# A change to a kernel

A Trainium2 kernel in raw Bass. Each change is traced through the code before it is run; then its result is given, and at the end why.

## The inputs

From the reference program:

~~~python
kernel_name = 'mk_prb_d1_jaxref_r4_3f738c'
~~~

The reference program's inputs, by name, type and shape:

~~~text
L0_attn_hidden_states: float32 [2, 1024, 1024]
L0_attn_q_weight: float32 [1024, 1024]
L0_attn_q_scale: float32 [1024]
L0_attn_k_weight: float32 [256, 1024]
L0_attn_k_scale: float32 [256]
L0_attn_v_weight: float32 [256, 1024]
L0_attn_v_scale: float32 [256]
L0_attn_o_weight: float32 [1024, 1024]
L0_attn_o_scale: float32 [1024]
L0_ffn_gate_w: int32 [1024, 3584]
L0_ffn_gate_z: int32 [8, 3584]
L0_ffn_gate_s: float32 [8, 3584]
L0_ffn_up_w: int32 [1024, 3584]
L0_ffn_up_z: int32 [8, 3584]
L0_ffn_up_s: float32 [8, 3584]
L0_ffn_down_w: int32 [3584, 1024]
L0_ffn_down_z: int32 [28, 1024]
L0_ffn_down_s: float32 [28, 1024]
~~~

## The kernel

This version passes the check below. Parts that the changes do not touch are left out, as marked.

~~~python
import concourse.bass as bass
from concourse import mybir
from contextlib import ExitStack
P = 128
T, H = 2048, 1024
S = 1024
KT = H // P
I = 3584
IT = I // P
PAIRS = IT // 2
D = 32
FQ, FK = 8, 2
NC = T // 512
NX = T // P
EPS = 1e-5
FMAX = 3.4028234663852886e38
XS = 256.0
QB = 4096.0
MU = 16384.0
UNITS, STEPS = 32, 512
LEAD = 27
PIECES = 6 * IT
HALVES = 2
RING = 4
FLOOR = 2.0 ** -60
RMAX = bass.bass_isa.ReduceOp.max
def round_of(u, kt):
    return 8 * u + kt
def duo_of(u, j, hp):
    return 8 * u + 2 * j + hp
GU_VISITS = 8 * IT
DN_VISITS = 2 * 2 * IT
HALF_VISITS = GU_VISITS + DN_VISITS
TURNS = (1, 2)
def gu_visit(hf, t, g):
    return HALF_VISITS * hf + 16 * (t // 2) + 2 * g + t % 2
def dn_visit(hf, oh, it, s):
    return HALF_VISITS * hf + GU_VISITS + 2 * IT * oh + 2 * it + s
DN_BLOCKS = 2 * (IT // 4)
HALF_BLOCKS = IT + DN_BLOCKS
def gu_block(hf, t):
    return HALF_BLOCKS * hf + t
def dn_block(hf, oh, q):
    return HALF_BLOCKS * hf + IT + (IT // 4) * oh + q
def block_visit(k):
    hf, j = k // HALF_BLOCKS, k % HALF_BLOCKS
    if j < IT:
        return gu_visit(hf, j, KT - 1)
    oh, q = (j - IT) // (IT // 4), (j - IT) % (IT // 4)
    return dn_visit(hf, oh, 4 * q + 3, 1)
class Tally:
    def __init__(self, sem):
        self.sem, self.base, self.n = sem, 0, 0
    def inc(self, ins):
        self.n += 1
        return ins.then_inc(self.sem, 1)
    def value(self):
        return self.base + self.n
    def enter(self, start, i, per):
        self.base, self.n = start + i * per, 0
    def leave(self, total):
        self.base, self.n = 0, total
def layer_kernel(nc, x, wq, sq, wk, sk, wv, sv, wo, so, gw, gz, gs, uw, uz, us, dw, dz, ds, out, zscr, wscr, yscr, kscr, vscr, rscr):
    f32, f16, i32 = mybir.dt.float32, mybir.dt.float16, mybir.dt.int32
    ALU = mybir.AluOpType
    ACT = mybir.ActivationFunctionType
    AX = mybir.AxisListType.X
    add, sub, mult, amin, amax, iseq = ALU.add, ALU.subtract, ALU.mult, ALU.min, ALU.max, ALU.is_equal
    ctx = ExitStack()
    with ctx:
        def sb(name, shape, dt=f32):
            return ctx.enter_context(nc.sbuf_tensor(name, shape, dt))
        def sem(name):
            return ctx.enter_context(nc.semaphore(name))
# ... lines 75 to 77 left out
        zone_b = zone[:, 64 * 256:139 * 256]
        def view(zone, kb, words, dt=f32):
            v = zone[:, kb * 256:kb * 256 + words]
            return v if dt == f32 else v.bitcast(dt)
        xs = view(zone_a, 0, 16384).rearrange("p (n c) -> p n c", n=NX)
        znat = view(zone_b, 12, 3072, i32)[0:IT, :]
        zf16 = view(zone_b, 24, 1536, f16)[0:IT, :]
        bn = view(zone_b, 30, NX * 12).rearrange("p (n c) -> p n c", n=NX)
# ... lines 86 to 92 left out
        rv2 = view(zone_b, 64, 1024).rearrange("p (n c) -> p n c", n=2)
        fin = view(zone_b, 68, 512, i32)
        qz = view(zone_a, 0, 16384, f16).rearrange("p (g h c) -> p g h c", g=16, h=2)
        vz = view(zone_b, 0, 4096).rearrange("p (g k d) -> p g k d", g=16, k=8)
        kz = view(zone_b, 16, 4096, f16).rearrange("p (n h c) -> p n h c", n=4, h=2)
        prob = view(zone_b, 0, 8192).rearrange("p (n c) -> p n c", n=8)
        qst = view(zone_b, 32, 3072, f16).rearrange("p (n h c) -> p n h c", n=3, h=4)
        kst = view(zone_b, 44, 1024, f16).rearrange("p (n c) -> p n c", n=2)
        vst = view(zone_b, 48, 512).rearrange("p (n k d) -> p n k d", n=2, k=8)
        num = view(zone_b, 56, 1024).rearrange("p (n c) -> p n c", n=2)
        den = view(zone_b, 60, 1024).rearrange("p (n c) -> p n c", n=2)
        duo = [view(zone_b, kb, 1024) for kb in (52, 64, 68)]
        wst = view(zone_b, 72, 512, i32)
        zone_d = zone_b[:, 74 * 256:75 * 256]
        mxs = zone_d[:, 0:64].rearrange("p (n h c) -> p n h c", n=2, h=2)
        mhl = zone_d[:, 64:80].bitcast(f16)
        ones = zone_d[:, 80:112]
        dcp = zone_d[:, 112:144].rearrange("p (n c) -> p n c", n=2)
        woT = view(zone_b, 32, 4096, f16).rearrange("p (k c) -> p k c", k=KT)
        woraw = view(zone_b, 48, 2048).rearrange("p (n c) -> p n c", n=2)
        wosg = view(zone_b, 64, 1024, f16).rearrange("p (n c) -> p n c", n=2)
        yo2 = view(zone_b, 64, 1024).rearrange("p (n c) -> p n c", n=2)
        fino = view(zone_b, 68, 1024, i32).rearrange("p (n c) -> p n c", n=2)
        ro = view(zone_b, 0, 2048).rearrange("p (n c) -> p n c", n=4)
        snat_g = view(zone_b, 0, 1024)[0:IT, :].rearrange("t (g c) -> t g c", g=KT)
# ... lines 118 to 122 left out
        def x_half(hf):
            return xT[:, hf].rearrange("p h k t -> p (h k t)").bitcast(f32)
        def sums(hf, oh):
            return x_half(hf)[:, 4096 * oh:4096 * oh + 4096].rearrange("p (o c) -> p o c", o=4)
        def rows(hf, n):
            if hf == 0:
                return view(zone, 96 + 8 * (n % 2), 2048).rearrange("p (b c) -> p b c", b=4)
            return x_half(0)[:, 2048 * n:2048 * n + 2048].rearrange("p (b c) -> p b c", b=4)
        id32 = sb("id32", [P, P])
        id16 = sb("id16", [P, P], f16)
        zone_c = sb("zone_c", [P, 736])
        zst = zone_c[:, 0:512].bitcast(f16).rearrange("p (n c) -> p n c", n=2)
        mrow = zone_c[:, 512:640].bitcast(f16).rearrange("p (n c) -> p n c", n=2)
        tab = zone_c[:, 0:IT * 16].rearrange("p (t m g) -> p t m g", t=IT, m=2)
# ... lines 137 to 139 left out
        def cols(a, n):
            return sm[:, a:a + n]
# ... lines 142 to 149 left out
        dinv = view(zone_b, 14, 224).rearrange("p (t o) -> p t o", t=IT)
        few = view(zone_b, 15, 448, i32)
        flo = view(zone_b, 17, 64)
        own = view(zone_b, 18, 64)
        ps = ctx.enter_context(nc.psum_tensor("ps", [P, 8, 512], f32))
        def bank16(b):
            return ps[:, b, :].bitcast(f16)
        names = """x_in0 x_in1 x_in2 x_in3 w_in0 w_in1 par_in snat_in znat_in z_out ident sgn_done abs_done wT_pe wT_out
            stat_ok std_ok norm_ok xc_ok xp_ok h_ok l_ok xh_pe xl_pe xh_out xl_out snat_pe z_ok pmx_ok pmr_ok
            cm_ok cmr_ok fac_ok chain
            qkv_pe y_ok r_ok h2_ok lq_ok vr_ok v_pe v_out
            kv_out q_in0 q_in1 q_in2 m_in0 m_in1 m_in2 k_in0 k_in1 v_in0 v_in1 const_ok
            s_pe max_ok mhl_ok m_pe mrow_ok st_pe exp_ok pv_pe dn_pe sum_ok ev_ok evd_ok
            dc_in0 dc_in1 rc_ok rs_out rb_in0 rb_in1 mu_ok oh_ok ol_ok
            piece_in sub_ok wz_out0 wz_out1 wgu_in0 wgu_in1 wd_in evb_ok
            wo_in0 wo_in1 wosgn_ok woabs_ok woT_pe woT_out co_ok o_pe yo_ok ro_ok acc_ok
            y_out0 y_out1 y_out2 y_out3 wr_in0 wr_in1 wr_in2 wr_in3
            first_pe second_pe act_ok dve_ok hi_ok lo_ok add_ok y_in0 y_in1 y_in2 y_in3 xr_in0 xr_in1 turn_pe turn_ok out_ok""".split()
        s = {n: sem(n) for n in names}
        WSRC = [(wq, i * P) for i in range(FQ)] + [(wk, i * P) for i in range(FK)] + [(wv, i * P) for i in range(FK)]
        NW = len(WSRC)
        QKV = [10, 11] + list(range(10))
        block = ctx.enter_context(nc.Block())
        @block.sync
        def _(sp):
            w_sem = [s["w_in0"], s["w_in1"]]
            def load_x(bt):
                for i in range(4 * bt, 4 * bt + 4):
                    b, r0 = i // 8, (i % 8) * P
                    sp.dma_start(xs[:, i, :], x[b, r0:r0 + P, :]).then_inc(s[f"x_in{bt}"], 16)
            def load_w(k):
                if k >= 2:
                    sp.wait_ge(s["sgn_done"], k - 1)
                    sp.wait_ge(s["abs_done"], k - 1)
                src, w0 = WSRC[k]
                sp.dma_start(wraw[:, k % 2, :], src[w0:w0 + P, :]).then_inc(w_sem[k % 2], 16)
            load_x(0)
            load_w(0)
# ... lines 188 to 206 left out
            def load_q(u):
                g, c0, buf = u // 2, 512 * (u % 2), u % 3
                for part, to in ((0, 0), (1, 32), (0, 64)):
                    for h in range(4):
                        sp.dma_start(qst[to:to + 32, buf, h, :], qz[32 * h:32 * h + 32, g, part, c0:c0 + 512]
                                     ).then_inc(s[f"q_in{buf}"], 16)
            def load_k(g):
                for part, to in ((0, 0), (0, 32), (1, 64)):
                    sp.dma_start(kst[to:to + 32, g % 2, :], kscr[g // 4, part, 32 * (g % 4):32 * (g % 4) + 32, :]
                                 ).then_inc(s[f"k_in{g % 2}"], 16)
            def load_v(g):
                sp.dma_start(vst[:, g % 2, :, :].rearrange("p k d -> p (k d)"), vscr[g, :, :]).then_inc(s[f"v_in{g % 2}"], 16)
            def load_m(u):
                sp.wait_ge(s["mrow_ok"], u + 1)
                for part in range(2):
                    sp.dma_start(qst[96 + part:97 + part, u % 3, :, :].rearrange("a h (q c) -> a (h q) c", q=4),
                                 mrow[16 * part:16 * part + 16, u % 2, :]).then_inc(s[f"m_in{u % 3}"], 16)
            def store_kv(b):
                sp.dma_start(kscr[2 * b:2 * b + 2].rearrange("n h p c -> p n h c"), kz[:, 2 * b:2 * b + 2, :, :]
                             ).then_inc(s["kv_out"], 16)
                sp.dma_start(vscr[8 * b:8 * b + 8].rearrange("g p c -> p g c"),
                             vz[:, 8 * b:8 * b + 8, :, :].rearrange("p g k d -> p g (k d)")).then_inc(s["kv_out"], 16)
            def compact_sums(u):
                sp.wait_ge(s["evd_ok"], u + 1)
                for h in range(4):
                    sp.dma_start(dcp[32 * h:32 * h + 32, u % 2, :],
                                 den[32 * h:32 * h + 1, u % 2, :].rearrange("a (j i) -> a j i", i=16)
                                 ).then_inc(s[f"dc_in{u % 2}"], 16)
            def store_inverse(u):
                sp.wait_ge(s["rc_ok"], u + 1)
                sp.dma_start(rscr[u, :].rearrange("(p i) -> p i", i=16), dcp[:, u % 2, :]).then_inc(s["rs_out"], 16)
            def spread_inverse(u):
                sp.wait_ge(s["rs_out"], 16 * (u + 1))
                for h in range(4):
                    sp.dma_start(den[32 * h:32 * h + 32, u % 2, :], rscr[u, 512 * h:512 * h + 512].partition_broadcast(32)
                                 ).then_inc(s[f"rb_in{u % 2}"], 16)
# ... lines 243 to 251 left out
            load_v(0)
            load_q(2)
            load_k(1)
            sp.wait_ge(s["lq_ok"], 40 + 1)
            sp.wait_ge(s["h2_ok"], 40)
            sp.wait_ge(s["v_out"], 8)
            store_kv(1)
            load_m(0)
            def load_piece(p):
                t, m, j = p // 6, p % 6 // 2, p % 2
                if m < 2:
                    src = (gw, uw)[m].rearrange("(g p) i -> p g i", p=P)[:, 4 * j:4 * j + 4, t * P:(t + 1) * P]
                    dst = wst.rearrange("p (g c) -> p g c", g=4)
                else:
                    src, dst = dw[t * P:(t + 1) * P, j * 512:(j + 1) * 512], wst
                sp.dma_start(dst, src).then_inc(s["piece_in"], 16)
                sp.dma_start(zst[:, j, :], zscr[t, m, j * 512:(j + 1) * 512].partition_broadcast(P)
                             ).then_inc(s["piece_in"], 16)
            def store_piece(p):
                t, m, j = p // 6, p % 6 // 2, p % 2
                sp.dma_start(wscr[t, m, :, j * 512:(j + 1) * 512], zst[:, j, :]).then_inc(s[f"wz_out{j}"], 16)
            def next_piece(p):
                sp.wait_ge(s["sub_ok"], p + 1)
                if p + 1 < PIECES:
                    if p >= 1:
                        sp.wait_ge(s[f"wz_out{(p + 1) % 2}"], 16 * ((p + 1) // 2))
                    load_piece(p + 1)
                store_piece(p)
            sp.wait_ge(s["z_out"], 16)
            load_piece(0)
            for e in range(STEPS):
                u, k = e // 16, e % 16
                if e % 3 == 0 and e // 3 < PIECES:
                    next_piece(e // 3)
                if u % 2 == 0 and k == 2 and u + 2 < UNITS:
                    if u:
                        sp.wait_ge(s["pv_pe"], round_of(u, 0))
                    load_v(u // 2 + 1)
                if k == 5 and u:
                    compact_sums(u - 1)
                if k == 7 and u + 1 < UNITS:
                    load_m(u + 1)
                if k == 11 and u:
                    store_inverse(u - 1)
                if k == 13 and u:
                    spread_inverse(u - 1)
                if k == 14 and u + 3 < UNITS:
                    sp.wait_ge(s["st_pe"], 16 * u + 16)
                    load_q(u + 3)
                    if u % 2 == 1:
                        if u == 11:
                            sp.wait_ge(s["kv_out"], 64)
                        load_k(u // 2 + 2)
            compact_sums(UNITS - 1)
            sp.wait_ge(s["pv_pe"], 8 * UNITS)
            sp.wait_ge(s["dn_pe"], 4 * UNITS)
            sp.wait_ge(s["sub_ok"], PIECES)
            sp.dma_start(snat_g, gs.rearrange("g (t c) -> t g c", c=P)).then_inc(s["snat_in"], 16)
            sp.dma_start(snat_u, us.rearrange("g (t c) -> t g c", c=P)).then_inc(s["snat_in"], 16)
            sp.dma_start(snat_d, ds).then_inc(s["snat_in"], 16)
            wo_sem = [s["wo_in0"], s["wo_in1"]]
            for i in range(FQ):
                if i == 2:
                    store_inverse(UNITS - 1)
                    spread_inverse(UNITS - 1)
                if i >= 2:
                    sp.wait_ge(s["wosgn_ok"], i - 1)
                    sp.wait_ge(s["woabs_ok"], i - 1)
                sp.dma_start(woraw[:, i % 2, :], wo[i * P:(i + 1) * P, :]).then_inc(wo_sem[i % 2], 16)
            def load_block(k):
                hf, j, buf = k // HALF_BLOCKS, k % HALF_BLOCKS, k % RING
                if j < IT:
                    src = wscr[j, 0:2, :, :].rearrange("m p c -> p m c")
                    dst = ring[:, buf, :].rearrange("p (m c) -> p m c", m=2)
                else:
                    oh, q = (j - IT) // (IT // 4), (j - IT) % (IT // 4)
                    src = wscr[4 * q:4 * q + 4, 2, :, 512 * oh:512 * oh + 512].rearrange("t p c -> p t c")
                    dst = ring[:, buf, :].rearrange("p (t c) -> p t c", t=4)
                if k >= RING:
                    sp.wait_ge(s["second_pe"], block_visit(k - RING) + 1)
                sp.dma_start(dst, src).then_inc(s[f"wr_in{buf}"], 16)
            def store_y(ot, m0, b):
                for s2 in range(2):
                    sp.wait_ge(s["acc_ok"], m0 + s2 + 3)
                    sp.nop(nofuse=True)
                    sp.dma_start(yscr[bass.ds(ot, 1), :, b * S + s2 * 512:b * S + s2 * 512 + 512].rearrange("a p c -> p (a c)"),
                                 ro[:, 2 * b + s2, :]).then_inc(s[f"y_out{2 * b + s2}"], 16)
            def load_sums(hf, oh):
                src = yscr[4 * oh:4 * oh + 4, :, hf * S:(hf + 1) * S].rearrange("o p c -> p o c")
                sp.dma_start(sums(hf, oh), src).then_inc(s[f"y_in{2 * hf + oh}"], 16)
            def rows_of(of, hf, n):
                oh, th = n // 2, n % 2
                return of[hf, 512 * th:512 * th + 512, 512 * oh:512 * oh + 512].rearrange("(b p) c -> p b c", p=P)
            def load_rows(hf, n):
                sp.dma_start(rows(hf, n), rows_of(x, hf, n)).then_inc(s[f"xr_in{n % 2}"], 16)
            def store_rows(hf, n):
                sp.wait_ge(s["turn_ok"], 4 * (4 * hf + n) + 4)
                sp.dma_start(rows_of(out, hf, n), rows(hf, n)).then_inc(s["out_ok"], 16)
            for j in range(2):
                sp.wait_ge(s[f"wz_out{j}"], 16 * (PIECES // 2))
            sp.wait_ge(s["woT_pe"], FQ)
            sp.wait_ge(s["woabs_ok"], FQ)
            load_block(0)
            load_block(1)
            for b in range(2):
                if b == 1:
                    sp.wait_ge(s["ol_ok"], UNITS)
                    load_block(2)
                    load_block(3)
# ... lines 361 to 372 left out
            def turn_rows(j, n):
                sp.wait_ge(s["second_pe"], dn_visit(0, 1, IT - 1, 1) + 1)
                load_rows(0, n)
                load_rows(0, n + 1)
                load_block(gu_block(1, 2 * j + 2))
                load_block(gu_block(1, 2 * j + 3))
                store_rows(0, n)
                store_rows(0, n + 1)
                sp.wait_ge(s["out_ok"], 16 * (n + 2))
# ... lines 382 to 395 left out
        def _(pool):
# ... lines 397 to 414 left out
            def add_pair(u, j, hp):
                n, e = duo_of(u, j, hp), 16 * u + 4 * j + hp
                pool.wait_ge(s["exp_ok"], e + 3)
                if n >= 3:
                    pool.wait_ge(s["dn_pe"], (n - 3) // 2 + 1)
                nc.gpsimd.tensor_tensor(duo[n % 3], prob[:, e % 8, :], prob[:, (e + 2) % 8, :], add).then_inc(s["sum_ok"], 1)
            def divide(u):
                pool.wait_ge(s[f"rb_in{u % 2}"], 64 * (u // 2 + 1))
                nc.gpsimd.tensor_tensor(num[:, u % 2, :], num[:, u % 2, :], den[:, u % 2, :], mult).then_inc(s["mu_ok"], 1)
            def tail_of(u):
                pool.wait_ge(s["oh_ok"], u + 1)
                c0 = 512 * (u % 2)
                nc.gpsimd.tensor_tensor(qz[:, u // 2, 1, c0:c0 + 512], num[:, u % 2, :], qz[:, u // 2, 0, c0:c0 + 512], sub
                                        ).then_inc(s["ol_ok"], 1)
            for u in range(UNITS):
                if u >= 2:
                    divide(u - 2)
                for j in range(4):
                    for hp in range(2):
                        add_pair(u, j, hp)
                    if u >= 2 and j == 0:
                        tail_of(u - 2)
            for u in range(UNITS - 2, UNITS):
                divide(u)
                tail_of(u)
            pool.wait_ge(s["pmx_ok"], 1)
            nc.gpsimd.partition_all_reduce(pmr, pmx, P, RMAX).then_inc(s["pmr_ok"], 1)
            pool.wait_ge(s["pmx_ok"], 2)
            nc.gpsimd.partition_all_reduce(pmr2, pmx2, P, RMAX).then_inc(s["pmr_ok"], 1)
            for j in range(4):
                pool.wait_ge(s[f"y_out{j}"], 16 * FQ + 16)
            def split_hidden(hf, t):
                n = IT * hf + t
                pool.wait_ge(s["dve_ok"], gu_visit(hf, t, KT - 1) + 1)
                nc.gpsimd.tensor_copy(hT[:, t, 0, :], sil[:, t % 2, :]).then_inc(s["hi_ok"], 1)
                pool.wait_ge(s["hi_ok"], n + 1)
                nc.gpsimd.tensor_tensor(hT[:, t, 1, :], sil[:, t % 2, :], hT[:, t, 0, :], sub).then_inc(s["lo_ok"], 1)
            def add_attention(hf, oh, s2):
                pool.wait_ge(s["act_ok"], dn_visit(hf, oh, IT - 1, s2) + 1)
                pool.wait_ge(s[f"y_in{2 * hf + oh}"], 16)
                to = sums(hf, oh)[:, 2 * s2, :]
                nc.gpsimd.tensor_tensor(to, to, sil[:, s2, :], add).then_inc(s["add_ok"], 1)
            for hf in range(HALVES):
                for t in range(IT):
                    if hf == 1 and t == 24:
                        pool.wait_ge(s["out_ok"], 16 * 4)
                    split_hidden(hf, t)
# ... lines 462 to 465 left out
        def _(act):
            A = nc.scalar.activation
            w_sem = [s["w_in0"], s["w_in1"]]
            def evac_x(i):
                act.wait_ge(s["xh_pe"], i + 1)
                A(xT[:, i // 8, 0, :, (i % 8) * P:(i % 8 + 1) * P], bank16(2 + 2 * (i % 2)).rearrange("p (k c) -> p k c", k=KT),
                  ACT.Copy).then_inc(s["xh_out"], 1)
                act.wait_ge(s["xl_pe"], i + 1)
                A(xT[:, i // 8, 1, :, (i % 8) * P:(i % 8 + 1) * P], bank16(3 + 2 * (i % 2)).rearrange("p (k c) -> p k c", k=KT),
                  ACT.Copy).then_inc(s["xl_out"], 1)
            def signs(bt):
                for k in range(3 * bt, 3 * bt + 3):
                    act.wait_ge(w_sem[k % 2], 16 * (k // 2 + 1))
                    if k >= 1:
                        act.wait_ge(s["wT_pe"], k)
                    A(wsg, wraw[:, k % 2, :], ACT.Sign).then_inc(s["sgn_done"], 1)
            def deviation(bt):
                act.wait_ge(s["stat_ok"], bt + 1)
                A(sd_, ve, ACT.Sqrt).then_inc(s["std_ok"], 1)
            signs(0)
            deviation(0)
            for bt in range(4):
                if bt + 1 < 4:
                    signs(bt + 1)
                for i in range(4 * bt, 4 * bt + 4):
                    if i % 4 == 2 and bt + 1 < 4:
                        deviation(bt + 1)
                    act.wait_ge(s["xc_ok" if i % 4 < 2 else "xp_ok"], 2 * bt + i % 2 + 1)
# ... lines 494 to 503 left out
            def act_qkv(b2, s2):
                c = 2 * b2 + s2
                for p in range(12):
                    f = QKV[p]
                    act.wait_ge(s["qkv_pe"], 12 * c + p + 1)
                    act.wait_ge(s["r_ok"], 12 * c + p + 1)
                    A(y2[:, p % 2, :], ps[:, p % 6, :], ACT.Copy, scale=cc[:, f:f + 1]).then_inc(s["y_ok"], 1)
                    if p >= 3:
                        head(c, b2, s2, p - 1)
                head(c, b2, s2, 11)
            def head(c, b2, s2, p):
                f = QKV[p]
                act.wait_ge(s["r_ok"], 12 * c + p + 3)
                src, k = (r2[:, p % 2, :], 0 if f < 8 else 1)
                if f < 8:
                    dst = qz[:, bass.ds(b2 * 8 + f, 1), 0, s2 * 512:(s2 + 1) * 512].rearrange("p a c -> p (a c)")
                else:
                    dst = kz[:, bass.ds(b2 * 2 + (f - 8), 1), 0, s2 * 512:(s2 + 1) * 512].rearrange("p a c -> p (a c)")
                act.nop(nofuse=True)
                A(dst, src, ACT.Copy, scale=fac[:, k:k + 1]).then_inc(s["h2_ok"], 1)
            with act.Fori(0, 2) as b2:
                act_qkv(b2, 0)
                act_qkv(b2, 1)
            def exp_step(e):
                act.wait_ge(s["st_pe"], e + 1)
                if e >= 8:
                    u, kt = (e - 8) // 16, (e - 8) % 16 // 2
                    act.wait_ge(s["pv_pe"], round_of(u, kt) + 1)
                    act.wait_ge(s["sum_ok"], duo_of(u, kt // 2, e % 2) + 1)
                A(prob[:, e % 8, :].rearrange("p (a c) -> p a c", a=2), ps[:, 2 + 2 * (e % 2):4 + 2 * (e % 2), :],
                  ACT.Exp, scale=gam[:, 0:1]).then_inc(s["exp_ok"], 1)
            def evacuate_values(u):
                act.wait_ge(s["pv_pe"], round_of(u, 7) + 1)
                if u >= 2:
                    act.wait_ge(s["ol_ok"], u - 1)
                A(num[:, u % 2, :], ps[:, 6, :], ACT.Copy).then_inc(s["ev_ok"], 1)
            def evacuate_sums(u):
                act.wait_ge(s["dn_pe"], 4 * u + 4)
                if u >= 2:
                    act.wait_ge(s["mu_ok"], u - 1)
                A(den[:, u % 2, :], ps[:, 7, :], ACT.Copy).then_inc(s["evd_ok"], 1)
            def head_of(u):
                act.wait_ge(s["mu_ok"], u + 1)
                c0 = 512 * (u % 2)
                A(qz[:, u // 2, 0, c0:c0 + 512], num[:, u % 2, :], ACT.Copy).then_inc(s["oh_ok"], 1)
            act.wait_ge(s["kv_out"], 64)
            exp_step(0)
            exp_step(1)
            for e in range(STEPS):
                u, k = e // 16, e % 16
                if e + 2 < STEPS:
                    exp_step(e + 2)
                if k == 0 and u:
                    evacuate_values(u - 1)
                if k == 4 and u:
                    evacuate_sums(u - 1)
                if k == 8 and u >= 2:
                    head_of(u - 2)
            evacuate_values(UNITS - 1)
            evacuate_sums(UNITS - 1)
            head_of(UNITS - 2)
            wo_sem = [s["wo_in0"], s["wo_in1"]]
            for i in range(FQ):
                if i == 4:
                    head_of(UNITS - 1)
                act.wait_ge(wo_sem[i % 2], 16 * (i // 2 + 1))
                if i >= 2:
                    act.wait_ge(s["woT_pe"], i - 1)
                A(wosg[:, i % 2, :], woraw[:, i % 2, :], ACT.Sign).then_inc(s["wosgn_ok"], 1)
            act.wait_ge(s["co_ok"], 1)
            act.sem_inc(s["yo_ok"], 2)
            def act_oproj(ot, m0):
                for s2 in range(2):
                    act.wait_ge(s["o_pe"], m0 + s2 + 1)
                    act.wait_ge(s["acc_ok"], m0 + s2 + 1)
                    act.nop(nofuse=True)
                    A(yo2[:, s2, :], ps[:, s2, :], ACT.Copy,
                      scale=cc[:, bass.ds(ot + 12, 1)]).then_inc(s["yo_ok"], 1)
# ... lines 582 to 585 left out
            def act_gate(hf, t, g):
# ... lines 587 to 591 left out
                else:
                    if IT * hf + t >= 2:
                        act.wait_ge(s["lo_ok"], IT * hf + t - 1)
                    if t < 2 and hf == 1:
                        act.wait_ge(s["add_ok"], 4)
                    A(sil[:, s2, :].rearrange("p (a c) -> p a c", a=2), pair, ACT.Silu,
                      scale=tab[:, t, 0, g:g + 1]).then_inc(s["act_ok"], 1)
            def act_down(hf, oh, it, s2):
                o = 4 * oh + 2 * s2
                pair = ps[:, 4 * s2:4 * s2 + 2, :]
                act.wait_ge(s["first_pe"], dn_visit(hf, oh, it, s2) + 1)
                if it < IT - 1:
                    A(pair, pair, ACT.Copy, scale=dtab[:, it, o:o + 1]).then_inc(s["act_ok"], 1)
                else:
                    act.wait_ge(s["lo_ok"], IT * (hf + 1))
                    if oh:
                        act.wait_ge(s["add_ok"], 4 * hf + s2 + 1)
                    A(sil[:, s2, :].rearrange("p (a c) -> p a c", a=2), pair, ACT.Copy,
                      scale=dtab[:, it, o:o + 1]).then_inc(s["act_ok"], 1)
# ... lines 611 to 620 left out
        def _(dve):
            V = nc.vector
            ch = Tally(s["chain"])
            def settle():
                dve.wait_ge(s["chain"], ch.value())
            w_sem = [s["w_in0"], s["w_in1"]]
            def weights(bt):
                for k in range(3 * bt, 3 * bt + 3):
                    dve.wait_ge(w_sem[k % 2], 16 * (k // 2 + 1))
                    V.tensor_reduce(ssum[:, k:k + 1], wraw[:, k % 2, :], AX, add,
                                    apply_absolute_value=True).then_inc(s["abs_done"], 1)
                    dve.wait_ge(s["wT_pe"], k + 1)
                    V.tensor_copy(wT[:, :, k * P:(k + 1) * P],
                                  bank16(k % 2).rearrange("p (k c) -> p k c", k=KT)).then_inc(s["wT_out"], 1)
# ... lines 635 to 671 left out
            def row_tails(tiles):
                for i in tiles:
                    dve.wait_ge(s["h_ok"], i + 1)
                    if i >= 2:
                        dve.wait_ge(s["xl_pe"], i - 1)
                    V.scalar_tensor_tensor(lst[:, i % 2, :], xs[:, i, :], fl[:, i:i + 1], hst[:, i % 2, :],
                                           mult, sub).then_inc(s["l_ok"], 1)
            weights(0)
            statistics(0)
# ... lines 681 to 693 left out
            def channel_scales(a, b):
                ch.inc(V.tensor_scalar(cc[:, a:b], ssum[:, a:b], 1.0 / H, 1e-8, mult, amax))
                settle()
                ch.inc(V.tensor_tensor(cc[:, a:b], cc[:, a:b], spar[:, a:b], mult))
                settle()
                ch.inc(V.tensor_scalar(cc[:, a:b], cc[:, a:b], FMAX, -FMAX, amin, amax))
                settle()
# ... lines 701 to 717 left out
            def guard(y, r, f):
                ch.inc(V.tensor_scalar(r, y, 1e6, -1e6, amin, amax))
                ch.inc(V.tensor_scalar(f, y, 0.0, 0.0, mult, iseq))
                settle()
                dve.nop(nofuse=True)
                return V.copy_predicated(r, f, y)
# ... lines 724 to 726 left out
            def dve_qkv(b2, s2):
                c = 2 * b2 + s2
                for p in range(12):
                    dve.wait_ge(s["y_ok"], 12 * c + p + 7)
                    dve.wait_ge(s["r_ok"], 12 * c + p + 2)
                    if p >= 2:
                        dve.wait_ge(s["lq_ok"], 10 * c + max(p - 3, 0) + 1)
                    dst = rv2[:, p, :] if p < 2 else r2[:, p % 2, :]
                    guard(y2[:, p % 2, :], dst, fin).then_inc(s["r_ok"], 1)
                    if p < 2:
                        dve.wait_ge(s["r_ok"], 12 * c + p + 3)
                        V.tensor_scalar(dst, dst, fac[:, 2:3], None, mult).then_inc(s["vr_ok"], 1)
                    if p >= 3:
                        tail(c, b2, s2, p - 1)
                    if p == 7:
                        for fv in range(2):
                            dve.wait_ge(s["v_pe"], 2 * c + fv + 1)
                            src = ps[:, 6 + fv, :].rearrange("p (t g d) -> p g t d", t=4, g=4)
                            to = vz[:, bass.ds(b2 * 8 + fv * 4, 4), 4 * s2:4 * s2 + 4, :]
                            dve.nop(nofuse=True)
                            V.tensor_copy(to, src).then_inc(s["v_out"], 1)
                tail(c, b2, s2, 11)
            def tail(c, b2, s2, p):
                f = QKV[p]
                dve.wait_ge(s["h2_ok"], 10 * c + p - 1)
                k = 0 if f < 8 else 1
                z, f0 = (qz, b2 * 8 + f) if f < 8 else (kz, b2 * 2 + (f - 8))
                hd = z[:, bass.ds(f0, 1), 0, s2 * 512:(s2 + 1) * 512].rearrange("p a c -> p (a c)")
                to = z[:, bass.ds(f0, 1), 1, s2 * 512:(s2 + 1) * 512].rearrange("p a c -> p (a c)")
                V.scalar_tensor_tensor(to, r2[:, p % 2, :], fac[:, k:k + 1], hd, mult, sub).then_inc(s["lq_ok"], 1)
            with dve.Fori(0, 2) as b2:
                ch.enter(ch0, b2, 48)
# ... lines 759 to 762 left out
            def row_max(i):
                u = i // 16
                if i % 16 == 0 and u >= 2:
                    dve.wait_ge(s["mhl_ok"], u - 1)
                for half in range(2):
                    dve.wait_ge(s["s_pe"], 2 * i + half + 1)
                    V.tensor_reduce(mxs[:, u % 2, half, i % 16:i % 16 + 1], ps[:, half, :], AX, amax).then_inc(s["max_ok"], 1)
            def split_max(u):
                dve.wait_ge(s["max_ok"], 32 * u + 32)
                m = mxs[:, u % 2, 0, :]
                ch.inc(V.tensor_tensor(m, m, mxs[:, u % 2, 1, :], amax))
                settle()
                ch.inc(V.tensor_scalar(mhl[:, 0:16], m, -1.0 / MU, None, mult))
                settle()
                V.scalar_tensor_tensor(mhl[:, 16:32], m, -1.0 / MU, mhl[:, 0:16], mult, sub).then_inc(s["mhl_ok"], 1)
            def copy_rows(u):
                dve.wait_ge(s["m_pe"], u + 1)
                V.tensor_copy(mrow[0:32, u % 2, :], ps[0:32, 7, 0:64].bitcast(f16)).then_inc(s["mrow_ok"], 1)
            def dequantise(p):
                dve.wait_ge(s["piece_in"], 32 * (p + 1))
                V.tensor_tensor(zst[:, p % 2, :], wst, zst[:, p % 2, :], sub).then_inc(s["sub_ok"], 1)
            def invert(u):
                dve.wait_ge(s[f"dc_in{u % 2}"], 64 * (u // 2 + 1))
                V.reciprocal(dcp[:, u % 2, :], dcp[:, u % 2, :]).then_inc(s["rc_ok"], 1)
            for i in range(LEAD):
                row_max(i)
                if i == 15:
                    split_max(0)
                if i == 17:
                    copy_rows(0)
            for e in range(STEPS):
                u, k = e // 16, e % 16
                if e + LEAD < STEPS:
                    row_max(e + LEAD)
                if k == 4 and u + 1 < UNITS:
                    split_max(u + 1)
                if k == 6 + 1 and u + 1 < UNITS:
                    copy_rows(u + 1)
                if k == 10 and u:
                    invert(u - 1)
                if e % 3 == 0 and e // 3 < PIECES:
                    dequantise(e // 3)
            wo_sem = [s["wo_in0"], s["wo_in1"]]
            def output_magnitude(i):
                dve.wait_ge(wo_sem[i % 2], 16 * (i // 2 + 1))
                V.tensor_reduce(ssum[:, 12 + i:13 + i], woraw[:, i % 2, :], AX, add,
                                apply_absolute_value=True).then_inc(s["woabs_ok"], 1)
            invert(UNITS - 1)
            for i in range(2):
                output_magnitude(i)
            for i in range(FQ):
# ... lines 814 to 824 left out
            for j in range(2):
                dve.wait_ge(s[f"wz_out{j}"], 16 * (PIECES // 2))
            ch.inc(V.tensor_scalar(tab.rearrange("p t m g -> p m g t"),
                                   ps[:, 6, 0:448].rearrange("p (m g t) -> p m g t", m=2, g=KT), 1.0 / XS, None, mult))
# ... lines 829 to 834 left out
            def limited(table, sizes, wide, mask):
                ch.inc(V.scalar_tensor_tensor(sizes, table, -1.0, table, mult, amax))
                settle()
                ch.inc(V.tensor_tensor(mask, sizes, wide, ALU.is_lt))
                settle()
                dve.nop(nofuse=True)
                ch.inc(V.copy_predicated(table, mask, wide))
                settle()
# ... lines 843 to 882 left out
            def dve_oproj(ot, m0, b):
                for s2 in range(2):
                    dve.wait_ge(s["yo_ok"], m0 + s2 + 3)
                    dve.wait_ge(s[f"y_out{2 * b + s2}"], ot * 16 + 16)
                    dve.wait_ge(s["acc_ok"], m0 + s2 + 1)
                    guard(yo2[:, s2, :], ro[:, 2 * b + s2, :], fino[:, s2, :]).then_inc(s["acc_ok"], 1)
# ... lines 889 to 894 left out
            def dve_up(hf, t, g):
                v, s2 = gu_visit(hf, t, g), t % 2
                pair = ps[:, 4 * s2 + 2:4 * s2 + 4, :]
                dve.wait_ge(s["second_pe"], v + 1)
                if g < KT - 1:
                    V.tensor_scalar(pair, pair, tab[:, t, 1, g:g + 1], None, mult).then_inc(s["dve_ok"], 1)
                else:
                    dve.wait_ge(s["act_ok"], v + 1)
                    h = sil[:, s2, :].rearrange("p (a c) -> p a c", a=2)
                    V.scalar_tensor_tensor(h, pair, tab[:, t, 1, g:g + 1], h, mult, mult).then_inc(s["dve_ok"], 1)
            def dve_down(hf, oh, it, s2):
                o = 4 * oh + 2 * s2 + 1
                pair = ps[:, 4 * s2 + 2:4 * s2 + 4, :]
                dve.wait_ge(s["second_pe"], dn_visit(hf, oh, it, s2) + 1)
                if it < IT - 1:
                    V.tensor_scalar(pair, pair, dtab[:, it, o:o + 1], None, mult).then_inc(s["dve_ok"], 1)
                else:
                    dve.wait_ge(s[f"y_in{2 * hf + oh}"], 16)
                    to = sums(hf, oh)[:, 2 * s2 + 1, :].rearrange("p (a c) -> p a c", a=2)
                    V.scalar_tensor_tensor(to, pair, dtab[:, it, o:o + 1], to, mult, add).then_inc(s["dve_ok"], 1)
            def dve_turn(hf, n, s2):
                m, th = 4 * hf + n, n % 2
                dve.wait_ge(s[f"xr_in{n % 2}"], 16 * (n // 2 + 1) if hf == 0 else 16 * 4)
                for b in range(4):
                    i = 8 * hf + 4 * th + b
                    dve.wait_ge(s["turn_pe"], 4 * m + b + 1)
                    V.scalar_tensor_tensor(rows(hf, n)[:, b, :], ps[:, 4 * s2 + b, :], mark[:, i:i + 1], rows(hf, n)[:, b, :],
                                           add, add).then_inc(s["turn_ok"], 1)
# ... lines 923 to 937 left out
        def _(pe):
            MM = nc.tensor.matmul
            TR = nc.tensor.transpose
            pe.wait_ge(s["ident"], 4)
            def weight_transposes(bt):
                for k in range(3 * bt, 3 * bt + 3):
                    pe.wait_ge(s["sgn_done"], k + 1)
                    if k >= 2:
                        pe.wait_ge(s["wT_out"], k - 1)
                    for t in range(KT):
                        last = TR(bank16(k % 2)[:, t * P:(t + 1) * P], wsg[:, t * P:(t + 1) * P], id16[:])
                    last.then_inc(s["wT_pe"], 1)
# ... lines 950 to 967 left out
            def pe_qkv(b2, s2):
                c = 2 * b2 + s2
                for p in range(12):
                    f = QKV[p]
                    pe.wait_ge(s["y_ok"], 12 * c + p + 1)
                    for kt in range(KT):
                        for part in range(2):
                            at = (part * KT + kt) * S + s2 * 512
                            last = MM(ps[:, p % 6, :], wT[:, kt, f * P:(f + 1) * P],
                                      xflat[:, bass.ds(b2 * (2 * KT * S) + at, 512)],
                                      start=(kt == 0 and part == 0), stop=(kt == KT - 1 and part == 1))
                    last.then_inc(s["qkv_pe"], 1)
                    if p == 5:
# ... lines 981 to 988 left out
            def row_scores(i, half):
                u = i // 16
                if i % 16 == 0 and half == 0:
                    pe.wait_ge(s[f"q_in{u % 3}"], 192 * (u // 3 + 1))
                    if u % 2 == 0:
                        pe.wait_ge(s[f"k_in{u // 2 % 2}"], 48 * (u // 4 + 1))
                if i:
                    pe.wait_ge(s["max_ok"], 2 * (i - 1) + half + 1)
                MM(ps[:, half, :], qst[0:96, u % 3, i % 16 // 4, i % 4 * P:(i % 4 + 1) * P],
                   kst[0:96, u // 2 % 2, half * 512:(half + 1) * 512], start=True, stop=True).then_inc(s["s_pe"], 1)
            def maxima_rows(u):
                pe.wait_ge(s["mhl_ok"], u + 1)
                if u >= 2:
                    pe.wait_ge(s["evd_ok"], u - 1)
                TR(ps[0:32, 7, 0:64].bitcast(f16), mhl[:, 0:32], id16[:]).then_inc(s["m_pe"], 1)
            def key_scores(e):
                u, kt, hp = e // 16, e % 16 // 2, e % 2
                if e % 16 == 0:
                    pe.wait_ge(s[f"m_in{u % 3}"], 32 * (u // 3 + 1))
                if e >= 2:
                    pe.wait_ge(s["exp_ok"], e - 1)
                for a in range(2):
                    last = MM(ps[:, 2 + 2 * (e % 2) + a, :], kst[0:98, u // 2 % 2, kt * P:(kt + 1) * P],
                              qst[0:98, u % 3, 2 * hp + a, :], start=True, stop=True)
                last.then_inc(s["st_pe"], 1)
            def values(u, kt):
                pe.wait_ge(s["exp_ok"], 16 * u + 2 * kt + 2)
                if kt == 0:
                    if u % 2 == 0:
                        pe.wait_ge(s[f"v_in{u // 2 % 2}"], 16 * (u // 4 + 1))
                    if u:
                        pe.wait_ge(s["ev_ok"], u)
                for h in range(4):
                    last = MM(ps[32 * h:32 * h + 32, 6, :], vst[:, u // 2 % 2, kt, :],
                              prob[:, (2 * kt + h // 2) % 8, h % 2 * 512:(h % 2 + 1) * 512], start=(kt == 0), stop=(kt == 7))
                last.then_inc(s["pv_pe"], 1)
            def pair_sums(u, j):
                n = duo_of(u, j, 0)
                pe.wait_ge(s["sum_ok"], n + 2)
                if j == 0:
                    pe.wait_ge(s["mrow_ok"], min(u + 2, UNITS))
                    if u:
                        pe.wait_ge(s["evd_ok"], u)
                for h in range(4):
                    last = MM(ps[32 * h:32 * h + 32, 7, :], ones, duo[(n + h // 2) % 3][:, h % 2 * 512:(h % 2 + 1) * 512],
                              start=(j == 0), stop=(j == 3))
                last.then_inc(s["dn_pe"], 1)
            pe.wait_ge(s["y_ok"], 12 * NC + 6)
            pe.wait_ge(s["v_out"], 2 * NC)
            for i in range(LEAD):
                for half in range(2):
                    row_scores(i, half)
                if i == 17:
                    maxima_rows(0)
                if i == 21:
                    pe.wait_ge(s["const_ok"], 2)
                    key_scores(0)
                    key_scores(1)
            for e in range(STEPS):
                u, k = e // 16, e % 16
                if e + LEAD < STEPS:
                    row_scores(e + LEAD, 0)
                if e + 2 < STEPS:
                    key_scores(e + 2)
                if e + LEAD < STEPS:
                    row_scores(e + LEAD, 1)
                if e % 4 == 0 and e >= 4:
                    t = e - 4
                    values(t // 16, t % 16 // 2)
                    values(t // 16, t % 16 // 2 + 1)
                    if e >= 8:
                        t = e - 8
                        pair_sums(t // 16, t % 16 // 4)
                elif k == 6 and u + 1 < UNITS:
                    maxima_rows(u + 1)
            values(UNITS - 1, 6)
            values(UNITS - 1, 7)
            pair_sums(UNITS - 1, 2)
            pair_sums(UNITS - 1, 3)
            pe.wait_ge(s["ev_ok"], UNITS)
            pe.wait_ge(s["evd_ok"], UNITS)
            pe.wait_ge(s["snat_in"], 48)
            for m, nat in enumerate((snat_g, snat_u)):
                for g in range(KT):
                    TR(ps[:, 6, m * 224 + g * IT:m * 224 + (g + 1) * IT], nat[:, g, :], id32[0:IT, 0:IT])
            for o in range(FQ):
                last = TR(ps[:, 7, o * IT:(o + 1) * IT], snat_d[:, o * P:(o + 1) * P], id32[0:IT, 0:IT])
            last.then_inc(s["snat_pe"], 1)
# ... lines 1077 to 1084 left out
            def pe_oproj(ot, m0, b):
                for s2 in range(2):
                    pe.wait_ge(s["yo_ok"], m0 + s2 + 1)
                    pe.nop(nofuse=True)
                    for kt in range(KT):
                        for part in range(2):
                            last = MM(ps[:, s2, :], woT[:, kt, bass.ts(ot, P)],
                                      qz[:, 8 * b + kt, part, s2 * 512:(s2 + 1) * 512],
                                      start=(kt == 0 and part == 0), stop=(kt == KT - 1 and part == 1))
                    last.then_inc(s["o_pe"], 1)
            for b in range(2):
                pe.wait_ge(s["ol_ok"], UNITS // 2 * (b + 1))
                with pe.Fori(0, FQ) as ot:
                    pe_oproj(ot, ot * 2 + 16 * b, b)
            def pe_gate_up(hf, t, g):
# ... lines 1100 to 1102 left out
                for m, freed, done in ((0, "act_ok", "first_pe"), (1, "dve_ok", "second_pe")):
                    if v >= 2:
                        pe.wait_ge(s[freed], v - 1)
                    for c in range(2):
                        for part in range(2):
                            last = MM(ps[:, 4 * s2 + 2 * m + c, :], ring[:, buf, m * H + g * P:m * H + (g + 1) * P],
                                      xT[:, hf, part, g, c * 512:(c + 1) * 512],
                                      start=(g == 0 and part == 0), stop=(part == 1), skip_group_check=(g > 0))
                    last.then_inc(s[done], 1)
            def pe_down(hf, oh, it, s2):
# ... lines 1113 to 1117 left out
                for m, freed, done in ((0, "act_ok", "first_pe"), (1, "dve_ok", "second_pe")):
                    pe.wait_ge(s[freed], v - 1)
                    o = 2 * s2 + m
                    for c in range(2):
                        for part in range(2):
                            last = MM(ps[:, 4 * s2 + 2 * m + c, :],
                                      ring[:, k % RING, (it % 4) * 512 + o * P:(it % 4) * 512 + (o + 1) * P],
                                      hT[:, it, part, c * 512:(c + 1) * 512],
                                      start=(it == 0 and part == 0), stop=(part == 1), skip_group_check=(it > 0))
                    last.then_inc(s[done], 1)
            def pe_turn(hf, n, s2, visits):
                oh, th = n // 2, n % 2
                pe.wait_ge(s["act_ok"], visits)
                pe.wait_ge(s["dve_ok"], visits)
                pe.wait_ge(s["add_ok"], 4 * hf + 2 * oh + 2)
                if hf == 1 and n >= 2:
                    pe.wait_ge(s["turn_ok"], 4 * (4 + n - 1))
                for b in range(4):
                    c0 = (4 * th + b) * P
                    for o in range(4):
                        last = TR(ps[:, 4 * s2 + b, o * P:(o + 1) * P], sums(hf, oh)[:, o, c0:c0 + P], id32[:])
                    last.then_inc(s["turn_pe"], 1)
# ... lines 1140 to 1157 left out
_INS = ['L0_attn_hidden_states', 'L0_attn_q_weight', 'L0_attn_q_scale', 'L0_attn_k_weight', 'L0_attn_k_scale',
# ... lines 1159 to 1161 left out
def kernel(**inputs):
# ... lines 1163 to 1168 left out
    for name in _INS:
        a = _np.ascontiguousarray(inputs[name])
        arrays[f"in_{name}_dram"] = a
        args.append(nc.dram_tensor(f"in_{name}_dram", a.shape, _mybir.dt.from_np(a.dtype), kind="ExternalInput").ap())
    args.append(nc.dram_tensor("out_0_dram", (2, 1024, 1024), _mybir.dt.float32, kind="ExternalOutput").ap())
    args.append(nc.dram_tensor("zero_points", (28, 3, 1024), _mybir.dt.float16, kind="Internal").ap())
    args.append(nc.dram_tensor("dequantised", (28, 3, 128, 1024), _mybir.dt.float16, kind="Internal").ap())
    args_kv = [nc.dram_tensor("keys", (4, 2, 128, 1024), _mybir.dt.float16, kind="Internal").ap(),
               nc.dram_tensor("values", (16, 128, 256), _mybir.dt.float32, kind="Internal").ap(),
               nc.dram_tensor("inverse_sums", (32, 2048), _mybir.dt.float32, kind="Internal").ap()]
    args.append(nc.dram_tensor("attention", (8, 128, 2048), _mybir.dt.float32, kind="Internal").ap())
# ... lines 1180 to 1183 left out
~~~

## The check

Each version is built for the chip and then run in the instruction-level simulator with its race detector on. The run must end, and the outputs must be finite and agree with the reference within bounds. A version can fail by a data race, a semaphore race, a deadlock, NaN or inf, wrong values, a read of memory that it has not written, or a refusal by the build. The simulator fills memory that was never written with NaN and refuses most reads of bytes that still belong to an earlier tile.

## Change 1, to the kernel above

~~~diff
--- before.py
+++ after.py
@@ -18,7 +18,7 @@
 QB = 4096.0
 MU = 16384.0
 UNITS, STEPS = 32, 512
-LEAD = 27
+LEAD = 25
 PIECES = 6 * IT
 HALVES = 2
 RING = 4
@@ -102,7 +102,7 @@
         num = view(zone_b, 56, 1024).rearrange("p (n c) -> p n c", n=2)
         den = view(zone_b, 60, 1024).rearrange("p (n c) -> p n c", n=2)
         duo = [view(zone_b, kb, 1024) for kb in (52, 64, 68)]
-        wst = view(zone_b, 72, 512, i32)
+        wst = [view(zone_b, kb, 512, i32) for kb in (50, 72)]
         zone_d = zone_b[:, 74 * 256:75 * 256]
         mxs = zone_d[:, 0:64].rearrange("p (n h c) -> p n h c", n=2, h=2)
         mhl = zone_d[:, 64:80].bitcast(f16)
@@ -161,7 +161,7 @@
             kv_out q_in0 q_in1 q_in2 m_in0 m_in1 m_in2 k_in0 k_in1 v_in0 v_in1 const_ok
             s_pe max_ok mhl_ok m_pe mrow_ok st_pe exp_ok pv_pe dn_pe sum_ok ev_ok evd_ok
             dc_in0 dc_in1 rc_ok rs_out rb_in0 rb_in1 mu_ok oh_ok ol_ok
-            piece_in sub_ok wz_out0 wz_out1 wgu_in0 wgu_in1 wd_in evb_ok
+            piece_in0 piece_in1 sub_ok wz_out0 wz_out1 wgu_in0 wgu_in1 wd_in evb_ok
             wo_in0 wo_in1 wosgn_ok woabs_ok woT_pe woT_out co_ok o_pe yo_ok ro_ok acc_ok
             y_out0 y_out1 y_out2 y_out3 wr_in0 wr_in1 wr_in2 wr_in3
             first_pe second_pe act_ok dve_ok hi_ok lo_ok add_ok y_in0 y_in1 y_in2 y_in3 xr_in0 xr_in1 turn_pe turn_ok out_ok""".split()
@@ -261,39 +261,37 @@
                 t, m, j = p // 6, p % 6 // 2, p % 2
                 if m < 2:
                     src = (gw, uw)[m].rearrange("(g p) i -> p g i", p=P)[:, 4 * j:4 * j + 4, t * P:(t + 1) * P]
-                    dst = wst.rearrange("p (g c) -> p g c", g=4)
+                    dst = wst[j].rearrange("p (g c) -> p g c", g=4)
                 else:
-                    src, dst = dw[t * P:(t + 1) * P, j * 512:(j + 1) * 512], wst
-                sp.dma_start(dst, src).then_inc(s["piece_in"], 16)
+                    src, dst = dw[t * P:(t + 1) * P, j * 512:(j + 1) * 512], wst[j]
+                sp.dma_start(dst, src).then_inc(s[f"piece_in{j}"], 16)
                 sp.dma_start(zst[:, j, :], zscr[t, m, j * 512:(j + 1) * 512].partition_broadcast(P)
-                             ).then_inc(s["piece_in"], 16)
+                             ).then_inc(s[f"piece_in{j}"], 16)
             def store_piece(p):
                 t, m, j = p // 6, p % 6 // 2, p % 2
                 sp.dma_start(wscr[t, m, :, j * 512:(j + 1) * 512], zst[:, j, :]).then_inc(s[f"wz_out{j}"], 16)
-            def next_piece(p):
-                sp.wait_ge(s["sub_ok"], p + 1)
-                if p + 1 < PIECES:
-                    if p >= 1:
-                        sp.wait_ge(s[f"wz_out{(p + 1) % 2}"], 16 * ((p + 1) // 2))
-                    load_piece(p + 1)
-                store_piece(p)
             sp.wait_ge(s["z_out"], 16)
             load_piece(0)
+            load_piece(1)
             for e in range(STEPS):
                 u, k = e // 16, e % 16
                 if e % 3 == 0 and e // 3 < PIECES:
-                    next_piece(e // 3)
+                    sp.wait_ge(s["sub_ok"], e // 3 + 1)
+                    store_piece(e // 3)
+                if e % 3 == 2 and e // 3 + 2 < PIECES:
+                    sp.wait_ge(s[f"wz_out{e // 3 % 2}"], 16 * (e // 6 + 1))
+                    load_piece(e // 3 + 2)
                 if u % 2 == 0 and k == 2 and u + 2 < UNITS:
                     if u:
                         sp.wait_ge(s["pv_pe"], round_of(u, 0))
                     load_v(u // 2 + 1)
-                if k == 5 and u:
+                if k == 7 and u:
                     compact_sums(u - 1)
-                if k == 7 and u + 1 < UNITS:
+                if k == 8 and u + 1 < UNITS:
                     load_m(u + 1)
-                if k == 11 and u:
+                if k == 13 and u:
                     store_inverse(u - 1)
-                if k == 13 and u:
+                if k == 15 and u:
                     spread_inverse(u - 1)
                 if k == 14 and u + 3 < UNITS:
                     sp.wait_ge(s["st_pe"], 16 * u + 16)
@@ -432,7 +430,7 @@
                 for j in range(4):
                     for hp in range(2):
                         add_pair(u, j, hp)
-                    if u >= 2 and j == 0:
+                    if u >= 2 and j == 2:
                         tail_of(u - 2)
             for u in range(UNITS - 2, UNITS):
                 divide(u)
@@ -555,9 +553,9 @@
                     exp_step(e + 2)
                 if k == 0 and u:
                     evacuate_values(u - 1)
-                if k == 4 and u:
+                if k == 5 and u:
                     evacuate_sums(u - 1)
-                if k == 8 and u >= 2:
+                if k == 7 and u >= 2:
                     head_of(u - 2)
             evacuate_values(UNITS - 1)
             evacuate_sums(UNITS - 1)
@@ -779,8 +777,8 @@
                 dve.wait_ge(s["m_pe"], u + 1)
                 V.tensor_copy(mrow[0:32, u % 2, :], ps[0:32, 7, 0:64].bitcast(f16)).then_inc(s["mrow_ok"], 1)
             def dequantise(p):
-                dve.wait_ge(s["piece_in"], 32 * (p + 1))
-                V.tensor_tensor(zst[:, p % 2, :], wst, zst[:, p % 2, :], sub).then_inc(s["sub_ok"], 1)
+                dve.wait_ge(s[f"piece_in{p % 2}"], 32 * (p // 2 + 1))
+                V.tensor_tensor(zst[:, p % 2, :], wst[p % 2], zst[:, p % 2, :], sub).then_inc(s["sub_ok"], 1)
             def invert(u):
                 dve.wait_ge(s[f"dc_in{u % 2}"], 64 * (u // 2 + 1))
                 V.reciprocal(dcp[:, u % 2, :], dcp[:, u % 2, :]).then_inc(s["rc_ok"], 1)
@@ -794,11 +792,11 @@
                 u, k = e // 16, e % 16
                 if e + LEAD < STEPS:
                     row_max(e + LEAD)
-                if k == 4 and u + 1 < UNITS:
+                if k == 6 and u + 1 < UNITS:
                     split_max(u + 1)
-                if k == 6 + 1 and u + 1 < UNITS:
+                if k == 7 and u + 1 < UNITS:
                     copy_rows(u + 1)
-                if k == 10 and u:
+                if k == 12 and u:
                     invert(u - 1)
                 if e % 3 == 0 and e // 3 < PIECES:
                     dequantise(e // 3)
@@ -1052,16 +1050,15 @@
                     key_scores(e + 2)
                 if e + LEAD < STEPS:
                     row_scores(e + LEAD, 1)
-                if e % 4 == 0 and e >= 4:
+                if e % 4 == 2:
+                    values(u, k // 2 - 1)
+                elif e % 4 == 0 and e >= 4:
                     t = e - 4
-                    values(t // 16, t % 16 // 2)
                     values(t // 16, t % 16 // 2 + 1)
                     if e >= 8:
-                        t = e - 8
-                        pair_sums(t // 16, t % 16 // 4)
-                elif k == 6 and u + 1 < UNITS:
+                        pair_sums((e - 8) // 16, (e - 8) % 16 // 4)
+                elif k == 7 and u + 1 < UNITS:
                     maxima_rows(u + 1)
-            values(UNITS - 1, 6)
             values(UNITS - 1, 7)
             pair_sums(UNITS - 1, 2)
             pair_sums(UNITS - 1, 3)
~~~

### Trace

1. Hunks in order.
- `LEAD` goes 27 → 25. It sets the offset of `row_scores` and `row_max`, so it touches PSUM banks 0 and 1, `mxs`, `s_pe` and `max_ok`.
- `wst` becomes two views at 50 KiB and 72 KiB of `zone_b`.
- `piece_in` splits into `piece_in0` and `piece_in1`.
- `load_piece` uses `wst[j]`. `next_piece` goes. Pieces 0 and 1 are preloaded, the store sits at e%3==0 and the reload of p+2 at e%3==2. Touches `zst`, `sub_ok`, `wz_out*`.
- Sync: compact k 5→7, `load_m` 7→8, store 11→13, spread 13→15.
- Pool: `tail_of` moves from j==0 to j==2.
- ACT: `evacuate_sums` 4→5, `head_of` 8→7.
- DVE: `dequantise` waits by parity; `split_max` 4→6, `copy_rows` stays at 7, `invert` 10→12.
- PE: `values` is issued singly at e%4==2 and e%4==0; `maxima_rows` moves to k==7.

2. Does `wst[0]` overlap anything live? 512 words are 2 KiB, so it holds KiB 50–52. `qst` takes 32–44, `kst` 44–48, `vst` (512 words) 48–50, `duo[0]` 52–56, `num` 56–60, `den` 60–64, `duo[1]` and `duo[2]` 64–72, `wst[1]` 72–74, `zone_d` 74–75. The gap at 50 is free in the attention phase. Later `woraw` covers 48–56, and its first load follows `sp.wait_ge(s["sub_ok"], PIECES)`, after the last read of either `wst`. Earlier tenants are partly in left-out lines (86–92). Before `load_piece(0)` the queue has waited `lq_ok` 41, `h2_ok` 40, `v_out` 8 and, in `load_m(0)`, `mrow_ok` 1, which lies beyond the DVE's projection work.

3. `load_piece(1)` now runs early and writes `zst[:, 1]`, words 256–512 of `zone_c`. `mrow` starts at word 512, so there is no overlap. `zscr` is ready through `z_out` 16.

4. Can piece p+2 land on p's data? At e=3p sync waits `sub_ok` p+1 and stores p. At e=3p+2 it waits `wz_out{p%2}` for 16*(e//6+1), and e//6 = p//2. For p=0 that is `wz_out0`≥16; p=1 (e=5) `wz_out1`≥16; p=80 (e=242) `wz_out0`≥656, 41 stores of even parity; p=165 (e=497) `wz_out1`≥1328, 83 odd stores. So both the read of `wst[p%2]` and the store from `zst` are over. Last load is piece 167, last store at e=501<512. Each parity ends at 84 stores, equal to `PIECES // 2`.

5. Can the parity count be met by the wrong DMA? Each piece adds 32 to its semaphore, and `dequantise(p)` waits 32*(p//2+1). Piece p+2, the next on that semaphore, is issued only after `sub_ok` p+1. The full count therefore comes only from the intended pieces, respecting the Trainium skill's warning on its DMA page about two transfers sharing a semaphore.

6. Does `dequantise(p)` at DVE e=3p wait on a load not yet issued? The load is at sync e=3p-4, whose newest DVE wait is `sub_ok` p-1 from DVE e=3p-6. No cycle.

7. `split_max(u+1)` needs `max_ok` 32u+64, rows through i=16u+31. At k=6, `row_max(16u+6+25)` is exactly i=16u+31, issued just before it. For u=0 that is `max_ok` 64 at e=6. The next row, 16(u+2) at k=7, waits `mhl_ok` u+1, set by `split_max(u)` earlier. `LEAD`=25 and k=6 fit. The lead loops still reach i=15, 17 and 21.

8. Maxima at k=7. PE issues `row_scores(16u+32, ·)`, needing `max_ok` from row 16u+31 (DVE k=6), then `maxima_rows(u+1)`, needing `mhl_ok` u+2 (DVE k=6) and `evd_ok` u. DVE at k=7 does `row_max(16u+32)`, then `copy_rows(u+1)`, needing `m_pe` u+2. PE's scores precede the transpose, so both engines advance. `evd_ok` u comes at ACT k=5, after `exp_step(16u+7)`, whose keys PE issues at k=5, and `dn_pe` 4u from `pair_sums(u-1,3)` at PE k=4. It is therefore available at k=7.

Is bank 7 overwritten? The transpose follows `evd_ok` u, and `pair_sums(u,0)` at k=8 waits `mrow_ok` u+2 and `evd_ok` u. All accesses are chained. `mhl` is rewritten only after `copy_rows(u)` saw `m_pe` u+1.

9. Order of `values`. e=2 gives kt 0; e=4 has t=0, kt 1; e=6 kt 2; e=8 kt 3; e=14 kt 6; e=16 has t=12, unit 0 kt 7; e=18 unit 1 kt 0. Last: e=510 kt 6, then the explicit `values(UNITS - 1, 7)`. Every pair appears once in order, so removing the explicit kt 6 is matched. `start`/`stop` stay at kt 0 and 7.

Is kt 0 too early? It waits `exp_ok` 16u+2, `v_in` and `ev_ok` u. `evacuate_values(u-1)` is at ACT k=0 and needs `pv_pe` 8u, from kt 7 at PE e=16u. Its `exp_step(16u+2)` uses keys issued at PE e=16u. That closes without a cycle. Bank 6 is not restarted before ACT read it.

10. Pair sums: e=8 gives (0,0), e=508 gives (31,1), and the tail does (31,2), (31,3). At e=8 `sum_ok` 2 needs `exp_ok` 4 only; the removed `t = e - 8` is inlined with the same value. `exp_step(13)` needs `sum_ok` 4, whose `add_pair` n=3 needs `dn_pe` 1 from PE e=8; key scores 13 come at PE e=11.

11. Inverse chain: compact at sync k=7 follows `evd_ok` (ACT k=5); invert at DVE k=12; store at sync k=13 (`rc_ok`); spread at k=15 (`rs_out`); `divide(u-1)` at the start of Pool unit u+1. First need of Pool in unit u+1 is `exp_step(16(u+1)+8)` at ACT k=6, so PE key scores stall no earlier than k=8 there. Sync at 16u+15 waits only DVE/PE steps up to 16u+15. At k=14 its `st_pe` 16u+16 comes from PE k=13. No cycle. `den` is spread into only after `dc_in`, `rc_ok` and `rs_out`.

12. `tail_of(u-2)` at j==2 waits `oh_ok` u-1 from `head_of(u-2)` at ACT k=7, which waits `divide(u-2)` at Pool's unit start. Before k=7 ACT's `exp_step(16u+9)` needs only `add_pair(u,0,1)`, ahead of the tail. `evacuate_values(u)` waits `ol_ok` u-1, the tail of unit u-2 in Pool unit u; ACT reaches it at k=0 of u+1. For u=31, `ol_ok` 30 comes from unit 31. `num` is thus not overwritten early.

13. `load_m(u+1)` at k=8 needs `mrow_ok` u+2 (DVE k=7) and feeds `key_scores(16u+16)` at PE k=14. `mrow` reuse is ordered: PE passed `m_in` for unit u-1 long before `m_pe` u+2. `load_q(u+3)` at k=14 now precedes its use at PE e=16u+23 by more than before.

14. Left-out parts might name `piece_in` or `wst`; nothing printed does. The new `sub` operand keeps its dtype, partitions and shape.

15. Weighing: no wait is unreachable and no buffer is reused unguarded. The riskiest new access is the early reload of `wst[j]`/`zst`, closed by `sp.wait_ge(s["sub_ok"], e // 3 + 1)` and the `wz_out` wait. The tightest schedule is `split_max` at k=6, which fits exactly. The forecast is a pass.

Verdict before the run: it passes the check (chance of passing: 88 in 100).

### Result

The version passed the check. It also gave the right result on a Trainium2 chip.

## Why change 1 passed

A near version failed with a semaphore race:

~~~text
SemaphoreRace: DVE (I-8813) waits for semaphore $175 piece_in >= 32, which can be met by SP (I-168) (incremented it to 16), SP (I-169) (incremented it to 32) and also by SP (I-170) (incremented it to 48), SP (I-171) (incremented it to 64): on hardware the wait may pass after either.
~~~

From that version to this one:

~~~diff
--- before.py
+++ after.py
@@ -162,5 +162,5 @@
             s_pe max_ok mhl_ok m_pe mrow_ok st_pe exp_ok pv_pe dn_pe sum_ok ev_ok evd_ok
             dc_in0 dc_in1 rc_ok rs_out rb_in0 rb_in1 mu_ok oh_ok ol_ok
-            piece_in sub_ok wz_out0 wz_out1 wgu_in0 wgu_in1 wd_in evb_ok
+            piece_in0 piece_in1 sub_ok wz_out0 wz_out1 wgu_in0 wgu_in1 wd_in evb_ok
             wo_in0 wo_in1 wosgn_ok woabs_ok woT_pe woT_out co_ok o_pe yo_ok ro_ok acc_ok
             y_out0 y_out1 y_out2 y_out3 wr_in0 wr_in1 wr_in2 wr_in3
@@ -265,7 +265,7 @@
                 else:
                     src, dst = dw[t * P:(t + 1) * P, j * 512:(j + 1) * 512], wst[j]
-                sp.dma_start(dst, src).then_inc(s["piece_in"], 16)
+                sp.dma_start(dst, src).then_inc(s[f"piece_in{j}"], 16)
                 sp.dma_start(zst[:, j, :], zscr[t, m, j * 512:(j + 1) * 512].partition_broadcast(P)
-                             ).then_inc(s["piece_in"], 16)
+                             ).then_inc(s[f"piece_in{j}"], 16)
             def store_piece(p):
                 t, m, j = p // 6, p % 6 // 2, p % 2
@@ -778,5 +778,5 @@
                 V.tensor_copy(mrow[0:32, u % 2, :], ps[0:32, 7, 0:64].bitcast(f16)).then_inc(s["mrow_ok"], 1)
             def dequantise(p):
-                dve.wait_ge(s["piece_in"], 32 * (p + 1))
+                dve.wait_ge(s[f"piece_in{p % 2}"], 32 * (p // 2 + 1))
                 V.tensor_tensor(zst[:, p % 2, :], wst[p % 2], zst[:, p % 2, :], sub).then_inc(s["sub_ok"], 1)
             def invert(u):
~~~

The riskiest point is the second load in flight. The change issues `load_piece(0)` and `load_piece(1)` back to back, two DMAs of 16 each. With one counter, `dequantise(0)` waits for `piece_in` >= 32, and piece 1's increments could fill that count while piece 0 is still landing. The near version did this. Its message names the DVE wait at 32, met by I-168 and I-169 (likely piece 0) or by I-170 and I-171 (likely piece 1).

The Trainium skill's DMA page gives the chip rule: the writes of DMAs through the same engines are not ordered, and two in flight on one semaphore can satisfy a wait before the first has landed. The remedy it states is one semaphore per in-flight slot.

Here `dve.wait_ge(s[f"piece_in{p % 2}"], 32 * (p // 2 + 1))` counts one slot only. The next load on that slot is piece p+2, issued after `sp.wait_ge(s["sub_ok"], e // 3 + 1)` at e = 3p and the `wz_out` wait at e = 3p+2. So the full count can come only from the intended pieces. The kernel before the change had a single `wst` and issued `load_piece(p + 1)` only after `sub_ok` p+1, which made one counter safe. On a chip the near version is not run.

The trace in hindsight. The forecast was right. Step 5 decided it: per-parity counts, with p+2 issued only after `sub_ok` p+1. Step 4 supports it; its values recount: 656 at e=242, 1328 at e=497, last store e=501.

Step 11 is false in "waits only DVE/PE steps up to 16u+15": sync also waits `evd_ok` from ACT in `compact_sums` at k=7, and the DMA counts `rs_out` at k=15 and `wz_out`. Step 12 is false in "needs only `add_pair(u,0,1)`": `exp_step(16u+9)` also waits `st_pe` 16u+10 and `pv_pe` 8u+1. Neither makes a cycle.

Step 2 (earlier tenants) and step 14 leaned on left-out lines; the simulator pass settles that doubt for the simulator, and the chip run gave the right result.

To carry over. When a change puts a second DMA load in flight while the reader waits for the first alone, check that each slot has its own completion semaphore, and that the next load on that slot is issued only after the reader of the previous one has signalled.
